# A change to a kernel

A Trainium2 kernel in raw Bass. Each change is traced through the code before it is run; then its result is given, and at the end why.

## The inputs

From the reference program:

~~~python
kernel_name = 'mk_flamingo_gated_d2_seqx_r8_1e4a97'
~~~

The reference program's inputs, by name, type and shape:

~~~text
x: float32 [16, 256, 128]
ctx_1024: float32 [16, 64, 128]
mask_BxS2_if1: int32 [16, 64]
mask_BxS2_ik0: int32 [16, 64]
g_xattn: float32 [2]
g_ffn: float32 [2]
L0_xattn_Wq: float32 [128, 128]
L0_xattn_Wk: float32 [128, 128]
L0_xattn_Wv: float32 [128, 128]
L0_xattn_Wo: float32 [128, 128]
L0_ffn_wqkv: float32 [2, 128, 1536]
L0_ffn_q_scale: float32 [2, 64]
L0_ffn_k_scale: float32 [2, 64]
L0_ffn_wo: float32 [2, 512, 128]
L0_ffn_ln_g: float32 [2, 128]
L0_ffn_ln_b: float32 [2, 128]
L0_ffn_w1: float32 [2, 128, 682]
L0_ffn_b1: float32 [2, 682]
L0_ffn_w2: float32 [2, 341, 128]
L0_ffn_b2: float32 [2, 128]
L1_xattn_Wq: float32 [128, 128]
L1_xattn_bq: float32 [128]
L1_xattn_Wk: float32 [128, 128]
L1_xattn_bk: float32 [128]
L1_xattn_Wv: float32 [128, 128]
L1_xattn_bv: float32 [128]
L1_xattn_Wfc: float32 [128, 128]
L1_xattn_bfc: float32 [128]
L1_ffn_router_w: float32 [8, 128]
L1_ffn_w1: float32 [128, 1536]
L1_ffn_w2: float32 [1536, 128]
~~~

## The kernel

This version passes the check below. Parts that the changes do not touch are left out, as marked.

~~~python
from contextlib import ExitStack
import numpy as np
import concourse.bass as bass
from concourse import mybir
F32 = mybir.dt.float32
F32R = mybir.dt.float32r
BF16 = mybir.dt.bfloat16
I32 = mybir.dt.int32
U32 = mybir.dt.uint32
ALU = mybir.AluOpType
ACT = mybir.ActivationFunctionType
AX_X = mybir.AxisListType.X
P = 128
D = 128
B, S, SC = 16, 256, 64
T = B * S // P
UPS = S // P
# ... lines 18 to 20 left out
LH, LD, WIN = 8, 64, 64
LP = LH // 2
INNER = LH * LD
# ... lines 24 to 29 left out
UNROLL = 4
# ... lines 31 to 33 left out
def position_tables():
    f = np.float32
    half = np.arange(0, LD, 2, dtype=f)
    inv = f(1.0) / np.power(f(10000.0), half / f(LD))
# ... lines 38 to 40 left out
    base = (half + f(0.4 * LD)) / f(1.4 * LD)
# ... lines 42 to 45 left out
    sgn = np.concatenate([-np.ones(LD // 2, f), np.ones(LD // 2, f)])
    c = np.stack([cos * sc * f(QK_SCALE), cos / sc], 1)
    s = np.stack([sin * sc * sgn * f(QK_SCALE), sin / sc * sgn], 1)
    lay = lambda a: a.reshape(UPS, P, 2, LD).transpose(1, 0, 2, 3).reshape(P, -1).astype(f)
    return lay(c), lay(s)
def constants():
# ... lines 52 to 62 left out
    iota = np.broadcast_to(np.arange(E, dtype=f), (P, E))
    c32 = np.concatenate([np.eye(P, dtype=f), own, half, iota, cos, sin, tri, causal], 1)
    x, q = p // WIN, p % WIN
    m = np.zeros((P, UPS, 2, WIN), f)
    k = np.arange(WIN)
    for u in range(UPS):
# ... lines 69 to 77 left out
def after(eng, sem, count):
    if count > 0:
        eng.wait_ge(sem, count)
# ... lines 81 to 83 left out
class Shared:
    def __init__(self, nc, a, out, ctx):
# ... lines 86 to 88 left out
        self.x, self.y, self.y2 = sb("x", T * D), sb("y", T * D), sb("y2", T * D)
# ... lines 90 to 93 left out
        o, nt = P, UPS * 2 * LD
# ... lines 95 to 100 left out
        self.cos_t, self.sin_t = c32[:, o:o + nt], c32[:, o + nt:o + 2 * nt]
        o += 2 * nt
        self.tri, self.causal = c32[:, o:o + P], c32[:, o + P:o + P + SC]
        self.ident16 = c16[:, 0:P]
        self.lmask = c16[:, P:].rearrange("p (u n) -> p u n", u=UPS)
# ... lines 106 to 119 left out
        self.wqkv, self.lwo = sb("wqkv", 3 * INNER), sb("lwo", LP * D)
        self.scl = sb("scl", 4 * LD)
# ... lines 122 to 129 left out
def tok(t, n):
    return t[:, D * n:D * n + D]
# ... lines 132 to 154 left out
def load_attention_weights(sp, g, l):
    a = g.a
    sp.dma_start(g.wqkv[:, :], a["L0_ffn_wqkv"][l]).then_inc(g.s_aw, 16)
    sp.dma_start(g.lwo[:, :].rearrange("p (c d) -> p c d", d=D), a["L0_ffn_wo"][l].rearrange("(c p) d -> p c d", p=P))\
        .then_inc(g.s_aw, 16)
    for i, name in enumerate(("L0_ffn_q_scale", "L0_ffn_k_scale")):
        v = a[name][l]
        sp.dma_start(g.scl[:, LD * i:LD * i + LD], v.partition_broadcast(P)).then_inc(g.s_aw, 16)
        lo = 2 * LD + LD * i
        sp.dma_start(g.scl[:, lo:lo + LD // 2], v[LD // 2:LD].partition_broadcast(P)).then_inc(g.s_aw, 16)
        sp.dma_start(g.scl[:, lo + LD // 2:lo + LD], v[0:LD // 2].partition_broadcast(P)).then_inc(g.s_aw, 16)
# ... lines 166 to 181 left out
class Norm:
# ... lines 183 to 190 left out
    def rstd(self, g, k, t):
        g.wait_ge(self.s_st, 2 * k + 2)
        after(g, self.s_nm, k - 1)
        g.tensor_scalar(t[:, 8:9], t[:, 7:8], 1e-5, None, ALU.add).then_inc(self.s_rs, 1)
        g.wait_ge(self.s_rs, 2 * k + 1)
        g.tensor_tensor(t[:, 9:10], t[:, 8:9], self.g.neg_half, ALU.pow).then_inc(self.s_rs, 1)
    def norm(self, v, k, t, dst, src):
        v.wait_ge(self.s_rs, 2 * k + 2)
        v.tensor_scalar(dst, src, t[:, 6:7], t[:, 9:10], ALU.subtract, ALU.mult).then_inc(self.s_nm, 1)
    def totals(self, k):
        return [(self.s_st, 2 * k), (self.s_rs, 2 * k), (self.s_nm, k)]
class Setup(Phase):
# ... lines 203 to 276 left out
    def small_parts(self, v, l):
        g = self.g
        for i in range(2):
            v.wait_ge(self.s_ks, 2 * l + i + 1)
            low, src = g.kT[l][HALF:P, B * SC * i:B * SC * i + B * SC], self.ps_k[i][HALF:P, :]
            if l:
                v.scalar_tensor_tensor(out=low, in0=src, scalar=g.bk[HALF:P, i:i + 1], in1=low, op0=ALU.add, op1=ALU.subtract)\
                    .then_inc(self.s_kl, 1)
            else:
                v.tensor_tensor(low, src, low, ALU.subtract).then_inc(self.s_kl, 1)
    def vector(self, v):
# ... lines 288 to 293 left out
        for n in range(B):
            v.wait_ge(self.s_vp, n + 1)
            v.tensor_tensor(tok(g.vall[0], n), self.ps_v[n % 4][:, 0:D], g.maskc[:, n:n + 1].broadcast_to([P, D]), ALU.mult)\
                .then_inc(self.s_ve, 1)
            v.tensor_tensor(tok(g.vall[1], n), self.ps_v[n % 4][:, D:2 * D], g.bv[:, :], ALU.add).then_inc(self.s_ve, 1)
            if n in (6, 12):
                self.small_parts(v, n // 12)
        for l in range(2):
            v.tensor_copy(self.maskf[l][:, :], self.maski[l][:, :]).then_inc(self.s_md, 1)
            v.wait_ge(self.s_md, 3 + 2 * l)
            v.tensor_scalar(g.padrow[l][HALF:HALF + 1, :], self.maskf[l][HALF:HALF + 1, :], 0.0, -1e10 * XD ** 0.5 if l else PADDED,
                            ALU.is_equal, ALU.mult).then_inc(self.s_md, 1)
# ... lines 306 to 310 left out
        v.tensor_tensor(kT, kT, self.maskf[1][:, :].unsqueeze(1).broadcast_to([P, 2, B * SC]), ALU.mult).then_inc(self.s_md, 1)
# ... lines 312 to 317 left out
class Cross(Phase):
    def __init__(self, g, first=None):
        super().__init__(g, "x")
        self.signals = first.signals if first else [g.sem(f"x_{i}") for i in (
            "z", "h", "hc", "q", "qc", "kb", "pr", "cr", "qr", "vb", "s", "e", "t", "tc", "o", "oc", "w", "up", "sm",
            "ot", "on", "nt", "nc")]
        self.s_z, self.s_h, self.s_hc, self.s_q, self.s_qc, self.s_kb, self.s_pr, self.s_cr, self.s_qr, self.s_vb, self.s_s, \
            self.s_e, self.s_t, self.s_tc, self.s_o, self.s_oc, self.s_w, self.s_up, self.s_sm, self.s_ot, self.s_on, \
            self.s_nt, self.s_nc = self.signals
        self.ln, self.ly = (first.ln, first.ly) if first else (Norm(g, "x_ln"), Norm(g, "x_ly"))
    def begin(self, l):
        self.room(l)
        self.st, self.st2, self.stat = self.many("st", 2, 16), self.many("st2", 2, 16), self.many("stat", 2, 2 * XH)
        self.h, self.hT = self.many("h", 2, D), self.many("hT", 2, D)
# ... lines 332 to 337 left out
        self.ps_s, self.ps_t = self.bank("ps_s", 2), self.bank("ps_t", 2)
        self.ps_x, self.ps_q, self.ps_o, self.ps_w = (self.bank(f"ps{i}") for i in range(4))
        self.close()
    def totals(self, l):
# ... lines 342 to 344 left out
        done += [(s, k) for s in (self.s_h, self.s_hc, self.s_q, self.s_qc, self.s_qr, self.s_s, self.s_e, self.s_t,
                                  self.s_tc, self.s_o, self.s_oc, self.s_w, self.s_up, self.s_ot, self.s_nt, self.s_nc)]
# ... lines 347 to 353 left out
    def tensor(self, pe, l):
        g, ps_s, ps_t, ps_o, ps_w = self.g, self.ps_s, self.ps_t, self.ps_o, self.ps_w
        for s in range(T + 9):
# ... lines 357 to 365 left out
            if 0 <= n < T:
                k = T * l + n
                pe.wait_ge(self.ln.s_nm, k + 1)
                after(pe, self.s_hc, k)
                pe.transpose(self.ps_x[:, 0:P], self.h[n % 2][:, :], g.ident).then_inc(self.s_h, 1)
            n = s - 3
            if 0 <= n < T:
                k = T * l + n
                pe.wait_ge(self.s_hc, k + 1)
                after(pe, self.s_qc, k)
                after(pe, self.s_qr, k)
                for i in range(2):
                    m = pe.matmul(self.ps_q[:, P * i:P * i + P], g.wq[l][:, P * i:P * i + P], self.hT[n % 2][:, :], start=True, stop=True)
                m.then_inc(self.s_q, 1)
            n = s - 7
            if 0 <= n < T:
                k = T * l + n
                pe.wait_ge(self.s_oc, k + 1)
# ... lines 384 to 387 left out
            if 0 <= n < T:
# ... lines 389 to 396 left out
                for i in range(2):
                    dst, at, half = ps_s[:, 512 * i:512 * i + 512], slice(512 * i, 512 * i + 512), slice(P * i, P * i + P)
                    pe.matmul(dst, self.qhh[n % 2][:, half], self.khl[b % 2][:, at], start=True, stop=False)
                    m = pe.matmul(dst, self.qlm[n % 2][0:rows, half], self.khm[b % 2][0:rows, at], start=False, stop=True)
                m.then_inc(self.s_s, 1)
# ... lines 402 to 408 left out
            if 0 <= n < T:
# ... lines 410 to 414 left out
                m.then_inc(self.s_t, 1)
            n = s - 6
            if 0 <= n < T:
# ... lines 418 to 421 left out
                for pair in range(XP):
                    r, j = divmod(pair, 4)
                    m = pe.matmul(ps_o[32 * j:32 * j + 32, P * r:P * r + P], self.vpair[b % 2][:, 32 * pair:32 * pair + 32],
                                  self.eT[n % 2][:, P * pair:P * pair + P], start=True, stop=True)
                m.then_inc(self.s_o, 1)
    def scalar(self, act, l):
        g, ps_o, ps_w = self.g, self.ps_o, self.ps_w
        for s in range(T + 9):
# ... lines 430 to 434 left out
            if 0 <= n < T:
# ... lines 436 to 438 left out
                act.activation(self.hT[n % 2][:, :], self.ps_x[:, 0:P], ACT.Copy).then_inc(self.s_hc, 1)
            n = s - 3
            if 0 <= n < T:
                k = T * l + n
                act.wait_ge(self.s_q, k + 1)
                after(act, self.s_s, k - 1)
                for i in range(2 if l else 1):
                    at = slice(P * i, P * i + P) if l else slice(0, 2 * P)
                    q = act.activation(self.qhh[n % 2][:, at], self.ps_q[:, at], ACT.Identity, bias=g.bq[:, i:i + 1] if l else 0.0)
                q.then_inc(self.s_qc, 1)
            n = s - 2
            if 0 <= n < T and n % 2 == 0:
                k, b = T * l + n, n // 2
                act.wait_ge(self.s_cr, 4 * (l + 1))
                after(act, self.s_s, k - 2)
                act.activation(self.khm[b % 2][HALF:HALF + 1, :].rearrange("p (h k) -> p h k", k=SC),
                               g.padrow[l][HALF:HALF + 1, SC * b:SC * b + SC].unsqueeze(1).broadcast_to([1, XH, SC]), ACT.Copy)\
                    .then_inc(self.s_pr, 1)
            n = s - 8
            if 0 <= n < T:
# ... lines 459 to 461 left out
                act.activation(self.onT[n % 2][:, :], ps_w[:, P:2 * P], ACT.Copy).then_inc(self.s_nc, 1)
            n = s - 5
            if 0 <= n < T:
                k = T * l + n
                act.wait_ge(self.s_t, k + 1)
                after(act, self.s_o, k - 1)
                act.activation(self.eT[n % 2][:, :], self.ps_t[:, :], ACT.Copy).then_inc(self.s_tc, 1)
            n = s - 6
            if 0 <= n < T:
                k = T * l + n
                act.wait_ge(self.s_o, k + 1)
                after(act, self.s_ot, k - 1)
                act.activation(self.od[n % 2][:, :], ps_o[:, 0:2 * P], ACT.Copy).then_inc(self.s_oc, 1)
    def vector(self, v, l):
        g, ps_s, ps_o, ps_w = self.g, self.ps_s, self.ps_o, self.ps_w
        for t in self.qlm:
            v.tensor_copy(t[HALF:P, :].rearrange("p (i t) -> p i t", i=2), g.tri[HALF:P, :].unsqueeze(1).broadcast_to([HALF, 2, P]))\
                .then_inc(self.s_cr, 1)
        for t in self.khm:
            v.tensor_copy(t[HALF:P, :].rearrange("p (h k) -> p h k", k=SC), g.causal[HALF:P, :].unsqueeze(1).broadcast_to([HALF, XH, SC]))\
                .then_inc(self.s_cr, 1)
        for s in range(T + (9 if l else 11)):
            n = s - 9
            if 0 <= n < T:
                v.wait_ge(self.s_w, T * l + n + 1)
                v.scalar_tensor_tensor(out=tok(g.x, n), in0=ps_w[:, 0:D], scalar=g.tg[:, l:l + 1], in1=tok(g.x, n),
                                       op0=ALU.mult, op1=ALU.add).then_inc(self.s_up, 1)
            n = s - 7
            if 0 <= n < T:
# ... lines 491 to 494 left out
                inv = self.stat[n % 2][:, XH:2 * XH].rearrange("p (r e) -> p r e", e=2)
                v.reciprocal(inv, o4[:, :, 16:18]).then_inc(self.s_on, 1)
                v.wait_ge(self.s_on, 2 * k + 1)
                v.tensor_tensor(self.on[n % 2][:, :].rearrange("p (r e d) -> p r e d", e=2, d=XD),
                                o4[:, :, 0:16].rearrange("p r (e d) -> p r e d", e=2),
                                inv.unsqueeze(3).broadcast_to([P, XP, 2, XD]), ALU.mult).then_inc(self.s_on, 1)
            n = s
            if 0 <= n < T:
                self.ln.stats(v, T * l + n, self.st[n % 2], tok(g.x, n))
            n = s - 1
            if 0 <= n < T:
                after(v, self.s_h, T * l + n - 1)
                self.ln.norm(v, T * l + n, self.st[n % 2], self.h[n % 2][:, :], tok(g.x, n))
            n = s - 3
            if 0 <= n < T:
                k = T * l + n
                v.wait_ge(self.s_qc, k + 1)
                after(v, self.s_s, k - 1)
                up = slice(0, HALF)
                if l:
                    for i in range(2):
                        at = slice(P * i, P * i + P)
                        q = v.scalar_tensor_tensor(out=self.qlm[n % 2][up, at], in0=self.ps_q[up, at], scalar=g.bq[up, i:i + 1],
                                                   in1=self.qhh[n % 2][up, at], op0=ALU.add, op1=ALU.subtract)
                else:
                    q = v.tensor_tensor(self.qlm[n % 2][up, :], self.ps_q[up, 0:2 * P], self.qhh[n % 2][up, :], ALU.subtract)
                q.then_inc(self.s_qr, 1)
            n = s - 11
            if not l and 0 <= n < T:
                self.ly.norm(v, n, self.st2[n % 2], tok(g.y, n), tok(g.x, n))
            n = s - 10
            if not l and 0 <= n < T:
                v.wait_ge(self.s_up, n + 1)
                self.ly.stats(v, n, self.st2[n % 2], tok(g.x, n))
            n = s - 4
            if 0 <= n < T:
                k = T * l + n
                v.wait_ge(self.s_s, k + 1)
                sc = ps_s[:, :].rearrange("p (h k) -> p h k", k=SC)
                v.tensor_reduce(self.stat[n % 2][:, 0:XH], sc, AX_X, ALU.max, negate=True).then_inc(self.s_sm, 1)
                v.wait_ge(self.s_sm, 2 * k + 1)
                after(v, self.s_t, k - 1)
                v.tensor_tensor(self.e[n % 2][:, :].rearrange("p (h k) -> p h k", k=SC), sc,
                                self.stat[n % 2][:, 0:XH].unsqueeze(2).broadcast_to([P, XH, SC]), ALU.add).then_inc(self.s_sm, 1)
    def gpsimd(self, p, l):
# ... lines 540 to 544 left out
        if l:
            for t in self.vpair:
                p.tensor_copy(t[:, :].rearrange("p (r c) -> p r c", c=32)[:, :, 16:18],
                              g.halves.unsqueeze(1).broadcast_to([P, XP, 2])).then_inc(self.s_z, 1)
            p.wait_ge(self.s_z, 6)
        for s in range(T + (4 if l else 10)):
# ... lines 551 to 554 left out
            if 0 <= n < T:
                self.ln.rstd(p, T * l + n, self.st[n % 2])
            n = s - 2
            if 0 <= n < T and n % 2 == 0:
                k, b = T * l + n, n // 2
                after(p, self.s_s, k - 2)
                for blk, rows in ((self.khl, P), (self.khm, HALF)):
                    src = g.kT[l][0:rows, :].rearrange("p (i n) -> p i n", i=2)[:, :, SC * b:SC * b + SC]
                    for i in range(2):
                        m = p.tensor_tensor(blk[b % 2][0:rows, 512 * i:512 * i + 512].rearrange("p (h k) -> p h k", k=SC),
                                            src[:, i, :].unsqueeze(1).broadcast_to([rows, XH // 2, SC]),
                                            g.own[0:rows, :].unsqueeze(2).broadcast_to([rows, XH // 2, SC]), ALU.mult)
# ... lines 567 to 569 left out
            if 0 <= n < T and n % 2 == 0:
                k, b = T * l + n, n // 2
                base = 3 * (T // 2) + 2 * b if l else 3 * b
                after(p, self.s_o, k - 2)
# ... lines 574 to 581 left out
                if not l:
                    p.tensor_tensor(self.vpair[b % 2][:, :].rearrange("p (r c) -> p r c", c=32)[:, :, 16:18],
                                    g.halves.unsqueeze(1).broadcast_to([P, XP, 2]),
                                    g.maskc[:, b:b + 1].unsqueeze(2).broadcast_to([P, XP, 2]), ALU.mult).then_inc(self.s_vb, 1)
def load_shifted(sp, h, s_d, src, n, k):
    r = n % UNROLL
# ... lines 588 to 591 left out
def landed(k):
    return (48 if k % 2 else 32) * (k // UNROLL + 1)
class Local(Phase):
    def __init__(self, g, first=None):
        super().__init__(g, "a")
        self.signals = first.signals if first else [g.sem(f"a_{i}") for i in (
            "tab", "z", "h", "hc", "vc", "t", "kc", "s", "en", "et", "o", "oc", "y", "yc", "qk", "v", "sq", "r", "ss", "n",
            "hr", "wh", "wr", "nq", "qc", "mx", "e", "ec")]
        self.s_tab, self.s_z, self.s_h, self.s_hc, self.s_vc, self.s_t, self.s_kc, self.s_s, self.s_en, self.s_et, self.s_o, \
            self.s_oc, self.s_y, self.s_yc, self.s_qk, self.s_v, self.s_sq, self.s_r, self.s_ss, self.s_n, self.s_hr, \
            self.s_wh, self.s_wr, self.s_nq, self.s_qc, self.s_mx, self.s_e, self.s_ec = self.signals
        self.s_d = first.s_d if first else [g.sem(f"a_d{i}") for i in range(UNROLL)]
        self.s_vx = first.s_vx if first else [g.sem(f"a_vx{i}") for i in range(4)]
    def begin(self, l):
        self.room(l)
        nt = UPS * 2 * LD
        self.rtab = self.sb("rtab", 2 * nt)
        self.h = self.many("h", UNROLL, D)
        self.hT, self.hTr = self.many("hT", UNROLL, D, F32R), self.many("hTr", UNROLL, D, F32R)
        self.wqh, self.wqr = self.sb("wqh", 3 * INNER, F32R), self.sb("wqr", 3 * INNER, F32R)
        self.sq = self.sb("sq", 2 * INNER)
        self.rot, self.rot2 = self.many("rot", 2, 2 * INNER), self.sb("rot2", 2 * INNER)
        self.stat = self.many("stat", 4, 64)
        self.qT = self.many("qT", 2, LP * P)
        self.kTr = self.many("kTr", 2, LP * S)
        self.vt, self.vx = self.many("vt", UNROLL, INNER), self.many("vx", 2, INNER)
        self.e, self.eT = self.many("e", 2, LP * 2 * P), self.many("eT", 2, LP * 2 * P)
        self.oT = self.many("oT", 2, INNER)
        self.ps_qk, self.ps_s, self.ps_t = self.bank("ps_qk", 2), self.bank("ps_s", 2), self.bank("ps_t", 2)
        self.ps_a, self.ps_b = self.bank("ps_a"), self.bank("ps_b")
        self.close()
    def totals(self, l):
        k = T * (l + 1)
        done = [(self.s_tab, 4 * (l + 1)), (self.s_z, 2 * (l + 1)), (self.s_wh, l + 1), (self.s_wr, l + 1), (self.s_qk, 2 * k),
                (self.s_sq, 2 * k), (self.s_r, 4 * k), (self.s_n, 4 * k), (self.s_qc, k), (self.s_mx, 5 * k), (self.s_s, 2 * k),
                (self.s_e, 8 * k), *((x, 4 * k) for x in self.s_vx)]
        done += [(s, landed(k - UNROLL + r)) for r, s in enumerate(self.s_d)]
        return done + [(s, k) for s in (self.s_h, self.s_hc, self.s_vc, self.s_t, self.s_kc, self.s_en, self.s_et,
                                        self.s_o, self.s_oc, self.s_y, self.s_yc, self.s_v, self.s_ss, self.s_hr, self.s_nq,
                                        self.s_ec)]
    def sync(self, sp, l):
        sp.wait_ge(self.s_z, 2 * l + 2)
        for s in range(T + 5):
            n = s
            if 0 <= n < T:
                k = T * l + n
                after(sp, self.s_h, k - UNROLL + 1)
                load_shifted(sp, self.h, self.s_d, self.g.y, n, k)
            n = s - 5
            if 0 <= n < T:
                k, half = T * l + n, slice(0, WIN) if n % 2 else slice(WIN, P)
                sp.wait_ge(self.s_vc, k + 1)
                after(sp, self.s_o, k - 3 if n % 2 else k - 2)
                sp.dma_start(self.vx[n // 2 % 2][half, :], self.vt[n % UNROLL][half, :]).then_inc(self.s_vx[n % 4], 16)
    def project_h(self, pe, dst, n, lo):
        h, hr = self.hT[n % UNROLL], self.hTr[n % UNROLL]
        pe.matmul(dst, h[:, :], self.wqh[:, lo:lo + 512], start=True, stop=False)
        pe.matmul(dst, h[:, :], self.wqr[:, lo:lo + 512], start=False, stop=False)
        return pe.matmul(dst, hr[:, :], self.wqh[:, lo:lo + 512], start=False, stop=True)
    def scores(self, pe, pair, e, x, u, b):
        rows, at = slice(LD * e, LD * e + LD), P * (LP * e + pair)
        ky = self.kTr[b % 2][rows, S * pair:S * pair + S].rearrange("p (w k) -> p w k", k=WIN)
        own, other = local_keys(2 * u + x)
        if other is None:
            ky = ky[:, own:own + 1, :].broadcast_to([LD, 2, WIN])
        elif other < own:
            ky = ky[:, other:own + 1, :][:, ::-1, :]
        else:
            ky = ky[:, own:other + 1, :]
        dst = self.ps_s[WIN * x:WIN * x + WIN, at:at + P].rearrange("p (w k) -> p w k", k=WIN)
        return pe.matmul(dst, self.qT[u][rows, P * pair + WIN * x:P * pair + WIN * x + WIN], ky, start=False, stop=(pair == LP - 1))
    def tensor(self, pe, l):
        g, ps_s, ps_t, ps_a, ps_b = self.g, self.ps_s, self.ps_t, self.ps_a, self.ps_b
        pe.wait_ge(self.s_wh, l + 1)
        pe.wait_ge(self.s_wr, l + 1)
        for s in range(T + 8):
            n = s - 5
            if 0 <= n < T:
                k, u, b = T * l + n, n % 2, n // 2
                pe.wait_ge(self.s_qc, k + 1)
                pe.wait_ge(self.s_kc, k + 1)
                for e in range(2):
                    after(pe, self.s_e, 8 * (k - 1) + 4 * e + 4)
                    pe.matmul(ps_s[:, 512 * e:512 * e + 512], g.ident16, g.lmask[:, u, :].unsqueeze(1).broadcast_to([P, LP, P]),
                              start=True, stop=False)
                    for pair in range(LP):
                        for x in range(2):
                            m = self.scores(pe, pair, e, x, u, b)
                    m.then_inc(self.s_s, 1)
            n = s - 1
            if 0 <= n < T:
                k = T * l + n
                pe.wait_ge(self.s_d[n % UNROLL], landed(k))
                after(pe, self.s_hc, k)
                after(pe, self.s_hr, k)
                after(pe, self.s_yc, k - 7)
                pe.transpose(ps_a[:, 0:P], self.h[n % UNROLL][:, :], g.ident).then_inc(self.s_h, 1)
            n = s - 6
            if 0 <= n < T:
                k = T * l + n
                pe.wait_ge(self.s_en, k + 1)
                pe.wait_ge(self.s_qc, min(k + 2, T * l + T))
                pe.wait_ge(self.s_kc, min(k + 2, T * l + T))
# ... lines 695 to 700 stand in the diff
                pe.wait_ge(self.s_ec, k + 1)
                if u:
                    pe.wait_ge(self.s_vx[n % 4 - 1], 16 * (k // 4 + 1))
                    pe.wait_ge(self.s_vx[n % 4], 16 * (k // 4 + 1))
                after(pe, self.s_oc, k)
                pe.wait_ge(self.s_vc, min(k + 3, T * l + T))
                for pair in range(LP):
                    for x in range(2):
                        vv = self.vx[b % 2] if 2 * u + x == 2 else self.vt[n % UNROLL]
                        for e in range(2):
                            at = P * (LP * e + pair) + WIN * x
                            m = pe.matmul(ps_b[LD * e:LD * e + LD, P * pair + WIN * x:P * pair + WIN * x + WIN],
                                          vv[:, P * pair + LD * e:P * pair + LD * e + LD],
                                          self.eT[u][:, at:at + WIN], start=True, stop=True)
                m.then_inc(self.s_o, 1)
            n = s - 4
            if 0 <= n < T:
                k = T * l + n
                pe.wait_ge(self.s_nq, k + 1)
                after(pe, self.s_ec, k - 1)
                for i in range(2 * LP):
                    if i == LP:
                        pe.wait_ge(self.s_n, 4 * k + 4)
                    m = pe.transpose(ps_t[:, P * i:P * i + P], self.rot[n % 2][:, P * i:P * i + P], g.ident)
                m.then_inc(self.s_t, 1)
            n = s - 2
            if 0 <= n < T:
# ... lines 728 to 748 stand in the diff
                after(pe, self.s_vc, k)
                after(pe, self.s_oc, k - 2)
                self.project_h(pe, ps_b[:, :], n, 1024).then_inc(self.s_v, 1)
    def scalar(self, act, l):
        g, ps_t, ps_b = self.g, self.ps_t, self.ps_b
        act.wait_ge(g.s_aw, g.n_aw * (l + 1))
        act.activation(self.wqh[:, :], g.wqkv[:, :], ACT.Copy).then_inc(self.s_wh, 1)
        for s in range(T + 7):
            n = s - 1
            if 0 <= n < T:
                k = T * l + n
                act.wait_ge(self.s_h, k + 1)
                after(act, self.s_v, k - UNROLL + 1)
                act.activation(self.hT[n % UNROLL][:, :], self.ps_a[:, 0:P], ACT.Copy).then_inc(self.s_hc, 1)
            n = s - 6
            if 0 <= n < T:
                k = T * l + n
                act.wait_ge(self.s_et, k + 1)
                after(act, self.s_o, k - 1)
                act.activation(self.eT[n % 2][:, :], ps_t[:, :], ACT.Copy).then_inc(self.s_ec, 1)
            n = s - 5
            if 0 <= n < T:
                k, stat = T * l + n, self.stat[n % 4]
                after(act, self.s_et, k - 1)
                for e in range(2):
                    act.wait_ge(self.s_mx, 5 * k + 2 * e + 2)
                    for pair in range(LP):
                        i, h = LP * e + pair, 48 + 2 * pair + e
# ... lines 777 to 788 stand in the diff
                act.wait_ge(self.s_t, k + 1)
                after(act, self.s_s, 2 * (k - 1))
                act.activation(self.kTr[b % 2][:, :].rearrange("p (r t) -> p r t", t=S)[:, :, P * u:P * u + P],
                               ps_t[:, 512:1024].rearrange("p (r t) -> p r t", t=P), ACT.Copy).then_inc(self.s_kc, 1)
# ... lines 793 to 798 stand in the diff
            if 0 <= n < T:
                k, u, b = T * l + n, n % 2, n // 2
                act.wait_ge(self.s_v, k + 1)
# ... lines 802 to 807 stand in the diff
        v.wait_ge(g.s_aw, g.n_aw * (l + 1))
        for u in range(UPS):
            for i, src in enumerate((g.cos_t, g.sin_t)):
                w = 2 * LD
                v.tensor_tensor(self.rtab[:, nt * i + w * u:nt * i + w * u + w], src[:, w * u:w * u + w],
                                g.scl[:, w * i:w * i + w], ALU.mult).then_inc(self.s_tab, 1)
        v.wait_ge(self.s_tab, 4 * (l + 1))
        v.wait_ge(self.s_z, 2 * (l + 1))
# ... lines 816 to 833 stand in the diff
                after(v, self.s_n, 4 * (k - 3))
# ... lines 835 to 856 stand in the diff
                k = T * l + n
                v.wait_ge(self.s_t, k + 1)
                after(v, self.s_s, 2 * (k - 1))
                v.tensor_copy(self.qT[n % 2][:, :], ps_t[:, 0:512]).then_inc(self.s_qc, 1)
            n = s - 5
            if 0 <= n < T:
# ... lines 863 to 889 stand in the diff
            p.memset(t[0:1, 64:D], 0.0).then_inc(self.s_z, 1)
        for s in range(T + 5):
# ... lines 892 to 908 stand in the diff
                p.wait_ge(self.s_mx, 5 * k + 5)
# ... lines 910 to 915 stand in the diff
        self.signals = first.signals if first else [g.sem(f"f_{i}") for i in (
            "z", "t", "hc", "g", "a", "y", "yc", "gl", "ac", "up")]
        self.s_z, self.s_t, self.s_hc, self.s_g, self.s_a, self.s_y, self.s_yc, self.s_gl, self.s_ac, self.s_up = self.signals
        self.s_d = first.s_d if first else [g.sem(f"f_d{i}") for i in range(UNROLL)]
        self.ln = first.ln if first else Norm(g, "f_ln")
    def begin(self, l):
        self.room(l)
        self.h, self.hn, self.hT = self.many("h", UNROLL, D), self.many("hn", 2, D), self.many("hT", 2, D)
        self.st = self.many("st", 2, 16)
        self.gl, self.act, self.yo = self.many("gl", 2, 3 * P), self.many("act", 2, 3 * P), self.many("yo", 2, D)
        self.ps_x, self.ps_y = [self.bank(f"ps_x{i}") for i in range(2)], [self.bank(f"ps_y{i}") for i in range(2)]
        self.ps_a, self.ps_g = [self.bank(f"ps_a{i}") for i in range(2)], [self.bank(f"ps_g{i}") for i in range(2)]
        self.close()
    def totals(self, l):
        k = T * (l + 1)
        done = [(self.s_z, 4 * (l + 1)), (self.s_gl, 3 * k), (self.s_ac, 3 * k)] + ([(self.s_up, T)] if l else [])
        done += [(s, landed(k - UNROLL + r)) for r, s in enumerate(self.s_d)]
        done += [(s, k) for s in (self.s_t, self.s_hc, self.s_g, self.s_a, self.s_y, self.s_yc)]
        return done + self.ln.totals(k)
    def sync(self, sp, l):
        sp.wait_ge(self.s_z, 4 * l + 2)
        for n in range(T):
            k = T * l + n
            after(sp, self.ln.s_nm, k - UNROLL + 1)
            load_shifted(sp, self.h, self.s_d, self.g.y2, n, k)
    def tensor(self, pe, l):
        g = self.g
        pe.wait_ge(g.s_mw, g.n_mw * (l + 1))
        for s in range(T + 7):
            n = s - 4
            if 0 <= n < T:
                k, u = T * l + n, n % 2
                pe.wait_ge(self.ln.s_nm, k + 1)
                after(pe, self.s_hc, k - 1)
                pe.transpose(self.ps_x[u][:, 0:P], self.hn[u][:, :], g.ident).then_inc(self.s_t, 1)
            n = s - 7
            if 0 <= n < T:
                k, u = T * l + n, n % 2
                pe.wait_ge(self.s_ac, 3 * k + 3)
                after(pe, self.s_yc, k - 1)
                for c, w in enumerate(HCH):
                    w += c == 2
                    m = pe.matmul(self.ps_y[u][:, 0:D], self.act[u][0:w, P * c:P * c + P], g.mw2[0:w, D * c:D * c + D],
                                  start=(c == 0), stop=(c == 2))
                m.then_inc(self.s_y, 1)
            n = s - 5
            if 0 <= n < T:
                k, u = T * l + n, n % 2
                pe.wait_ge(self.s_hc, k + 1)
                after(pe, self.s_gl, 3 * (k - 1))
                for c, w in enumerate(HCH):
                    m = pe.matmul(self.ps_g[u][0:w, P * c:P * c + P], g.mw1[:, HID + P * c:HID + P * c + w], self.hT[u][:, :],
                                  start=True, stop=True)
                m.then_inc(self.s_g, 1)
                after(pe, self.s_ac, 3 * (k - 1))
                for c, w in enumerate(HCH):
                    m = pe.matmul(self.ps_a[u][0:w, P * c:P * c + P], g.mw1[:, P * c:P * c + w], self.hT[u][:, :],
                                  start=True, stop=True)
                m.then_inc(self.s_a, 1)
    def scalar(self, act, l):
        g = self.g
        act.wait_ge(g.s_mw, g.n_mw * (l + 1))
        for s in range(T + 5):
            n = s - 4
            if 0 <= n < T:
                k, u = T * l + n, n % 2
                act.wait_ge(self.s_t, k + 1)
                after(act, self.s_g, k - 1)
                after(act, self.s_a, k - 1)
                act.activation(self.hT[u][:, :], self.ps_x[u][:, 0:P], ACT.Identity, bias=g.vec[:, 1:2], scale=g.vec[:, 0:1])\
                    .then_inc(self.s_hc, 1)
# ... lines 987 to 994 left out
    def vector(self, v, l):
# ... lines 996 to 998 left out
        for s in range(T + 9):
            n = s - 6
            if 0 <= n < T:
# ... lines 1002 to 1004 left out
                after(v, self.s_y, k - 1)
                for c, w in enumerate(HCH):
                    at = slice(P * c, P * c + P)
                    v.scalar_tensor_tensor(out=self.act[u][0:w, at], in0=self.ps_a[u][0:w, at], scalar=g.vec[0:w, 2 + c:3 + c],
                                           in1=self.gl[u][0:w, at], op0=ALU.add, op1=ALU.mult).then_inc(self.s_ac, 1)
            n = s - 3
            if 0 <= n < T:
                after(v, self.s_t, T * l + n - 1)
                self.ln.norm(v, T * l + n, self.st[n % 2], self.hn[n % 2][:, :], self.h[n % UNROLL][:, :])
            n = s - 9
            if l and 0 <= n < T:
                v.wait_ge(self.s_yc, T + n + 1)
                v.scalar_tensor_tensor(out=tok(g.x, n), in0=self.yo[n % 2][:, :], scalar=g.tg[:, 2:3], in1=tok(g.x, n),
                                       op0=ALU.mult, op1=ALU.add).then_inc(self.s_up, 1)
            n = s - 8
            if 0 <= n < T:
                v.wait_ge(self.s_y, T * l + n + 1)
                if l:
                    after(v, self.s_up, n - 1)
                dst = self.yo[n % 2][:, :] if l else tok(g.y, n)
                v.tensor_tensor(dst, self.ps_y[n % 2][:, 0:D], tok(g.y2, n), ALU.add).then_inc(self.s_yc, 1)
            n = s - 2
            if 0 <= n < T:
                k = T * l + n
                v.wait_ge(self.s_d[n % UNROLL], landed(k))
                self.ln.stats(v, k, self.st[n % 2], self.h[n % UNROLL][:, :])
    def gpsimd(self, p, l):
        for t in self.h[::UPS]:
# ... lines 1033 to 1035 left out
        for n in range(T):
            self.ln.rstd(p, T * l + n, self.st[n % 2])
class Experts(Phase):
    def __init__(self, g):
        super().__init__(g, "m")
        self.s_t, self.s_hc, self.s_r, self.s_p, self.s_y, self.s_up, self.s_h, self.s_re, self.s_sq, self.s_top, self.s_comb, \
            self.s_yw, self.s_out = (g.sem(f"m_{i}") for i in (
                "t", "hc", "r", "p", "y", "up", "h", "re", "sq", "top", "comb", "yw", "out"))
        self.ln = Norm(g, "m_ln")
        self.room()
        self.h, self.hT, self.st = self.many("h", 2, D), self.many("hT", 2, D), self.many("st", 2, 16)
# ... lines 1047 to 1051 left out
    def sync(self, sp):
        g = self.g
        for n in range(T):
            sp.wait_ge(self.s_up, n + 1)
            sp.dma_start(g.out.rearrange("b s d -> (b s) d")[P * n:P * n + P, :], tok(g.x, n)).then_inc(self.s_out, 16)
        sp.wait_ge(self.s_out, 16 * T)
    def tensor(self, pe):
        g = self.g
        pe.wait_ge(g.s_ew, 48)
        for s in range(T + 4):
            n = s - 2
            if 0 <= n < T:
                pe.wait_ge(self.ln.s_nm, n + 1)
                after(pe, self.s_hc, n)
                pe.transpose(self.ps_x[:, 0:P], self.h[n % 2][:, :], g.ident).then_inc(self.s_t, 1)
            n = s - 3
            if 0 <= n < T:
                pe.wait_ge(self.s_hc, n + 1)
                after(pe, self.s_p, n)
                pe.matmul(self.ps_r[:, 0:E], self.hT[n % 2][:, :], g.rw[:, :], start=True, stop=True).then_inc(self.s_r, 1)
                for b in range(CH // 4):
                    after(pe, self.s_re, 3 * (n - 1) + b + 1)
                    for i in range(4):
                        c = 4 * b + i
                        m = pe.matmul(self.ps_h[b][:, P * i:P * i + P], g.w1[:, P * c:P * c + P], self.hT[n % 2][:, :],
# ... lines 1077 to 1079 left out
            if 0 <= n < T:
                pe.wait_ge(self.s_sq, 3 * n + 3)
# ... lines 1082 to 1088 left out
                m.then_inc(self.s_y, 1)
    def scalar(self, act):
        for s in range(T + 3):
            n = s - 2
            if 0 <= n < T:
                act.wait_ge(self.s_t, n + 1)
                after(act, self.s_r, n - 1)
                after(act, self.s_h, 3 * (n - 1))
                act.activation(self.hT[n % 2][:, :], self.ps_x[:, 0:P], ACT.Copy).then_inc(self.s_hc, 1)
            n = s - 3
            if 0 <= n < T:
                up = self.up[n % 2]
                act.wait_ge(self.s_r, n + 1)
                after(act, self.s_top, 6 * (n - 1))
                act.activation(self.rt[n % 2][:, 0:E], self.ps_r[:, 0:E], ACT.Sigmoid).then_inc(self.s_p, 1)
                after(act, self.s_y, n - 1)
# ... lines 1105 to 1107 left out
                for b in range(CH // 4):
                    act.wait_ge(self.s_re, 3 * n + b + 1)
                    r = up[:, 512 * b:512 * b + 512]
                    act.activation(r, r, ACT.Square).then_inc(self.s_sq, 1)
    def vector(self, v):
        g = self.g
        for s in range(T + 5):
# ... lines 1115 to 1117 left out
            if later:
                v.wait_ge(self.s_comb, 4 * n + 4)
                v.wait_ge(self.s_y, n + 1)
                v.tensor_tensor(self.yw[n % 2][:, :].rearrange("p (e d) -> p e d", d=D),
                                self.ps_y[:, :].rearrange("p (e d) -> p e d", d=D),
                                rt[:, 40:48].unsqueeze(2).broadcast_to([P, E, D]), ALU.mult).then_inc(self.s_yw, 1)
# ... lines 1124 to 1127 left out
            if s < T:
                self.ln.stats(v, s, self.st[s % 2], tok(g.x, s))
# ... lines 1130 to 1132 left out
            if later:
                v.wait_ge(self.s_yw, 2 * n + 1)
                v.reduce_sum(self.ys[n % 2][:, :], self.yw[n % 2][:, :].rearrange("p (e d) -> p d e", d=D), axis=AX_X)\
# ... lines 1136 to 1139 left out
            if 0 <= s - 1 < T:
                m = s - 1
                after(v, self.s_t, m - 1)
                self.ln.norm(v, m, self.st[m % 2], self.h[m % 2][:, :], tok(g.x, m))
            if top:
                v.wait_ge(self.s_top, 6 * i + 3)
                v.tensor_tensor(t[:, 18:19], t[:, 8:9], t[:, 9:10], ALU.add).then_inc(self.s_top, 1)
            if later:
                v.wait_ge(self.s_yw, 2 * n + 2)
                v.scalar_tensor_tensor(out=tok(g.x, n), in0=self.ys[n % 2][:, :], scalar=g.tg[:, 3:4], in1=tok(g.x, n),
                                       op0=ALU.mult, op1=ALU.add).then_inc(self.s_up, 1)
            if top:
                v.wait_ge(self.s_top, 6 * i + 4)
                v.tensor_scalar(t[:, 18:19], t[:, 18:19], 1e-20, None, ALU.add).then_inc(self.s_top, 1)
                v.wait_ge(self.s_top, 6 * i + 5)
                v.reciprocal(t[:, 19:20], t[:, 18:19]).then_inc(self.s_top, 1)
    def gpsimd(self, p):
        g = self.g
        for s in range(T + 4):
            if s < T:
                self.ln.rstd(p, s, self.st[s % 2])
            n = s - 4
            if 0 <= n < T:
                t = self.rt[n % 2]
                p.wait_ge(self.s_top, 6 * n + 6)
                p.tensor_scalar(t[:, 20:22], t[:, 8:10], t[:, 19:20], None, ALU.mult).then_inc(self.s_comb, 1)
                p.wait_ge(self.s_comb, 4 * n + 1)
                p.tensor_scalar(t[:, 24:32], g.iota, t[:, 16:17], t[:, 20:21], ALU.is_equal, ALU.mult).then_inc(self.s_comb, 1)
                p.wait_ge(self.s_comb, 4 * n + 2)
                p.tensor_scalar(t[:, 32:40], g.iota, t[:, 17:18], t[:, 21:22], ALU.is_equal, ALU.mult).then_inc(self.s_comb, 1)
                p.wait_ge(self.s_comb, 4 * n + 3)
                p.tensor_tensor(t[:, 40:48], t[:, 24:32], t[:, 32:40], ALU.add).then_inc(self.s_comb, 1)
# ... lines 1172 to 1297 left out
~~~

## The check

Each version is built for the chip and then run in the instruction-level simulator with its race detector on. The run must end, and the outputs must be finite and agree with the reference within bounds. A version can fail by a data race, a semaphore race, a deadlock, NaN or inf, wrong values, a read of memory that it has not written, or a refusal by the build. The simulator fills memory that was never written with NaN and refuses most reads of bytes that still belong to an earlier tile. The race detector takes semaphore waits and drains, with what follows from them, as order. Queue order serves between TensorE's matmuls and transposes, except in the row-tile case below; on another engine it does not order a compute instruction's write after an earlier compute instruction's read, whatever the distance. It also counts as data races, when nothing orders them, two engines on one PSUM bank and 32-partition quadrant, reads included; two matmuls from different row tiles of one tiling mode into one bank and quadrant; and two Pool instructions in which different Q7 cores both read or both write the same 16 partitions, the cores being counted from each operand's start partition. A wait on an engine's compute instruction covers its earlier compute instructions. Most reads of SBUF or PSUM bytes last written under another tensor's name are refused, padding included.

## Change 1, to the kernel above

~~~diff
--- before.py
+++ after.py
@@ -695,6 +695,17 @@
                 for i in range(2 * LP):
                     m = pe.transpose(ps_t[:, P * i:P * i + P], self.e[n % 2][:, P * i:P * i + P], g.ident)
                 m.then_inc(self.s_et, 1)
+            n = s - 8
+            if 0 <= n < T:
+                k = T * l + n
+                pe.wait_ge(self.s_oc, k + 1)
+                after(pe, self.s_yc, k)
+                pe.wait_ge(self.s_hc, min(k + 8, T * l + T))
+                pe.wait_ge(self.s_hr, min(k + 8, T * l + T))
+                for pair in range(LP):
+                    m = pe.matmul(ps_a[:, 0:D], self.oT[n % 2][:, P * pair:P * pair + P], g.lwo[:, D * pair:D * pair + D],
+                                  start=(pair == 0), stop=(pair == LP - 1))
+                m.then_inc(self.s_y, 1)
             n = s - 7
             if 0 <= n < T:
                 k, u, b = T * l + n, n % 2, n // 2
@@ -728,21 +739,10 @@
                 k = T * l + n
                 pe.wait_ge(self.s_hc, k + 1)
                 pe.wait_ge(self.s_hr, k + 1)
-                after(pe, self.s_r, 4 * k)
-                after(pe, self.s_sq, 2 * k)
                 for i in range(2):
+                    after(pe, self.s_sq, 2 * (k - 1) + i + 1)
+                    after(pe, self.s_r, 4 * (k - 1) + 2 * i + 2)
                     self.project_h(pe, self.ps_qk[:, 512 * i:512 * i + 512], n, 512 * i).then_inc(self.s_qk, 1)
-            n = s - 8
-            if 0 <= n < T:
-                k = T * l + n
-                pe.wait_ge(self.s_oc, k + 1)
-                after(pe, self.s_yc, k)
-                pe.wait_ge(self.s_hc, min(k + 8, T * l + T))
-                pe.wait_ge(self.s_hr, min(k + 8, T * l + T))
-                for pair in range(LP):
-                    m = pe.matmul(ps_a[:, 0:D], self.oT[n % 2][:, P * pair:P * pair + P], g.lwo[:, D * pair:D * pair + D],
-                                  start=(pair == 0), stop=(pair == LP - 1))
-                m.then_inc(self.s_y, 1)
             n = s - 4
             if 0 <= n < T:
                 k = T * l + n
@@ -777,12 +777,12 @@
                         act.activation(self.e[n % 2][:, P * i:P * i + P], self.ps_s[:, P * i:P * i + P], ACT.Exp,
                                        bias=stat[:, 24 + i:25 + i], scale=stat[:, h:h + 1], accum_out=stat[:, 8 + i:9 + i])\
                             .then_inc(self.s_e, 1)
-            n = s - 2
-            if 0 <= n < T:
-                k = T * l + n
-                after(act, self.s_ss, k)
-                act.wait_ge(self.s_qk, 2 * k + 1)
-                act.activation(self.sq[:, 0:INNER], self.ps_qk[:, 0:INNER], ACT.Square).then_inc(self.s_sq, 1)
+            n = s - 7
+            if 0 <= n < T:
+                k = T * l + n
+                act.wait_ge(self.s_o, k + 1)
+                after(act, self.s_y, k - 1)
+                act.activation(self.oT[n % 2][:, :], ps_b[:, :], ACT.Copy).then_inc(self.s_oc, 1)
             n = s - 4
             if 0 <= n < T:
                 k, u, b = T * l + n, n % 2, n // 2
@@ -793,6 +793,12 @@
             n = s - 2
             if 0 <= n < T:
                 k = T * l + n
+                after(act, self.s_ss, k)
+                act.wait_ge(self.s_qk, 2 * k + 1)
+                act.activation(self.sq[:, 0:INNER], self.ps_qk[:, 0:INNER], ACT.Square).then_inc(self.s_sq, 1)
+            n = s - 2
+            if 0 <= n < T:
+                k = T * l + n
                 act.wait_ge(self.s_qk, 2 * k + 2)
                 act.activation(self.sq[:, INNER:], self.ps_qk[:, INNER:], ACT.Square).then_inc(self.s_sq, 1)
             n = s - 4
@@ -802,6 +808,34 @@
                 after(act, self.s_o, k - 3)
                 after(act, self.s_vx[n % 4], 16 * (k // 4))
                 act.activation(self.vt[n % UNROLL][:, :], ps_b[:, :], ACT.Copy).then_inc(self.s_vc, 1)
+    def maxima(self, v, l, n, e):
+        if 0 <= n < T:
+            k, st = T * l + n, self.stat[n % 4]
+            v.wait_ge(self.s_s, 2 * k + e + 1)
+            v.tensor_reduce(st[:, 4 * e:4 * e + 4], self.ps_s[:, 512 * e:512 * e + 512].rearrange("p (r k) -> p r k", k=P), AX_X,
+                            ALU.max, negate=True).then_inc(self.s_mx, 1)
+            v.wait_ge(self.s_mx, 5 * k + 2 * e + 1)
+            v.wait_ge(self.s_n, 4 * k + 2)
+            v.tensor_tensor(st[:, 24 + 4 * e:28 + 4 * e], st[:, 4 * e:4 * e + 4],
+                            st[:, 48:56].rearrange("p (r e) -> p e r", e=2)[:, e, :], ALU.mult).then_inc(self.s_mx, 1)
+    def rotate(self, v, l, n, i):
+        if 0 <= n < T:
+            k, u, nt = T * l + n, n % 2, UPS * 2 * LD
+            if i:
+                after(v, self.s_n, 4 * (k - 1) + 3)
+            else:
+                after(v, self.s_nq, k)
+            after(v, self.s_t, k - 1)
+            v.wait_ge(self.s_sq, 2 * k + i + 1)
+            at = slice(INNER * i, INNER * i + INNER)
+            qk, out1, out2 = (t[:, at].rearrange("p (h d) -> p h d", d=LD) for t in (self.ps_qk, self.rot[u], self.rot2))
+            lo = 2 * LD * u + LD * i
+            cos_, sin_ = self.rtab[:, lo:lo + LD], self.rtab[:, nt + lo:nt + lo + LD]
+            v.tensor_tensor(out1, qk, cos_.unsqueeze(1).broadcast_to([P, LH, LD]), ALU.mult).then_inc(self.s_r, 1)
+            swapped = qk.rearrange("p h (o d) -> p h o d", o=2)[:, :, ::-1, :]
+            v.tensor_tensor(out2.rearrange("p h (o d) -> p h o d", o=2), swapped,
+                            sin_.rearrange("p (o d) -> p o d", o=2).unsqueeze(1).broadcast_to([P, LH, 2, LD // 2]), ALU.mult)\
+                .then_inc(self.s_r, 1)
     def vector(self, v, l):
         g, ps_s, ps_t, ps_qk = self.g, self.ps_s, self.ps_t, self.ps_qk
         nt = UPS * 2 * LD
@@ -816,18 +850,14 @@
         v.wait_ge(self.s_wh, l + 1)
         v.tensor_tensor(self.wqr[:, :], g.wqkv[:, :], self.wqh[:, :], ALU.subtract).then_inc(self.s_wr, 1)
         for s in range(T + 8):
-            n = s - 5
-            if 0 <= n < T:
-                k, st = T * l + n, self.stat[n % 4]
-                for e in range(2):
-                    v.wait_ge(self.s_s, 2 * k + e + 1)
-                    v.tensor_reduce(st[:, 4 * e:4 * e + 4], ps_s[:, 512 * e:512 * e + 512].rearrange("p (r k) -> p r k", k=P), AX_X,
-                                    ALU.max, negate=True).then_inc(self.s_mx, 1)
-                    v.wait_ge(self.s_mx, 5 * k + 2 * e + 1)
-                    if e == 0:
-                        v.wait_ge(self.s_n, 4 * k + 3)
-                    v.tensor_tensor(st[:, 24 + 4 * e:28 + 4 * e], st[:, 4 * e:4 * e + 4],
-                                    st[:, 48:56].rearrange("p (r e) -> p e r", e=2)[:, e, :], ALU.mult).then_inc(self.s_mx, 1)
+            self.rotate(v, l, s - 3, 0)
+            self.maxima(v, l, s - 5, 0)
+            n = s - 1
+            if 0 <= n < T:
+                k, r = T * l + n, n % UNROLL
+                v.wait_ge(self.s_hc, k + 1)
+                after(v, self.s_v, k - UNROLL + 1)
+                v.tensor_tensor(self.hTr[r][:, :], self.ps_a[:, 0:P], self.hT[r][:, :], ALU.subtract).then_inc(self.s_hr, 1)
             n = s - 3
             if 0 <= n < T:
                 k = T * l + n
@@ -835,22 +865,16 @@
                 v.wait_ge(self.s_sq, 2 * k + 2)
                 v.reduce_sum(self.stat[n % 4][:, 32:48], self.sq[:, :].rearrange("p (h d) -> p h d", d=LD), axis=AX_X)\
                     .then_inc(self.s_ss, 1)
-            n = s - 1
-            if 0 <= n < T:
-                k, r = T * l + n, n % UNROLL
-                v.wait_ge(self.s_hc, k + 1)
-                after(v, self.s_v, k - UNROLL + 1)
-                v.tensor_tensor(self.hTr[r][:, :], self.ps_a[:, 0:P], self.hT[r][:, :], ALU.subtract).then_inc(self.s_hr, 1)
-            n = s - 7
-            if 0 <= n < T:
-                k = T * l + n
-                v.wait_ge(self.s_o, k + 1)
-                after(v, self.s_y, k - 1)
-                v.tensor_copy(self.oT[n % 2][:, :], self.ps_b[:, :]).then_inc(self.s_oc, 1)
+            self.maxima(v, l, s - 5, 1)
+            self.rotate(v, l, s - 3, 1)
+            n = s - 8
+            if 0 <= n < T:
+                v.wait_ge(self.s_y, T * l + n + 1)
+                v.tensor_tensor(tok(g.y2, n), self.ps_a[:, 0:D], tok(g.y, n), ALU.add).then_inc(self.s_yc, 1)
             n = s - 3
             if 0 <= n < T:
                 k, r = T * l + n, self.rot[n % 2][:, 0:INNER]
-                v.wait_ge(self.s_r, 4 * k + 4)
+                v.wait_ge(self.s_r, 4 * k + 2)
                 v.tensor_tensor(r, r, self.rot2[:, 0:INNER], ALU.add).then_inc(self.s_nq, 1)
             n = s - 4
             if 0 <= n < T:
@@ -863,27 +887,6 @@
                 k, stat = T * l + n, self.stat[n % 4]
                 v.wait_ge(self.s_e, 8 * k + 8)
                 v.reciprocal(stat[:, 16:24], stat[:, 8:16]).then_inc(self.s_mx, 1)
-            n = s - 2
-            if 0 <= n < T:
-                k, u = T * l + n, n % 2
-                after(v, self.s_n, 4 * (k - 1) + 1)
-                after(v, self.s_nq, k)
-                after(v, self.s_t, k - 1)
-                for i in range(2):
-                    v.wait_ge(self.s_sq, 2 * k + i + 1)
-                    at = slice(INNER * i, INNER * i + INNER)
-                    qk, out1, out2 = (t[:, at].rearrange("p (h d) -> p h d", d=LD) for t in (ps_qk, self.rot[u], self.rot2))
-                    lo = 2 * LD * u + LD * i
-                    cos_, sin_ = self.rtab[:, lo:lo + LD], self.rtab[:, nt + lo:nt + lo + LD]
-                    v.tensor_tensor(out1, qk, cos_.unsqueeze(1).broadcast_to([P, LH, LD]), ALU.mult).then_inc(self.s_r, 1)
-                    swapped = qk.rearrange("p h (o d) -> p h o d", o=2)[:, :, ::-1, :]
-                    v.tensor_tensor(out2.rearrange("p h (o d) -> p h o d", o=2), swapped,
-                                    sin_.rearrange("p (o d) -> p o d", o=2).unsqueeze(1).broadcast_to([P, LH, 2, LD // 2]),
-                                    ALU.mult).then_inc(self.s_r, 1)
-            n = s - 8
-            if 0 <= n < T:
-                v.wait_ge(self.s_y, T * l + n + 1)
-                v.tensor_tensor(tok(g.y2, n), self.ps_a[:, 0:D], tok(g.y, n), ALU.add).then_inc(self.s_yc, 1)
     def gpsimd(self, p, l):
         g = self.g
         for t in self.h[::UPS]:
@@ -892,17 +895,11 @@
             n = s - 3
             if 0 <= n < T:
                 k, t = T * l + n, self.stat[n % 4]
-                r = self.rot[n % 2][:, INNER:]
-                p.wait_ge(self.s_r, 4 * k + 4)
-                p.tensor_tensor(r, r, self.rot2[:, INNER:], ALU.add).then_inc(self.s_n, 1)
                 p.wait_ge(self.s_ss, k + 1)
                 after(p, self.s_e, 8 * (k - 3))
                 p.tensor_scalar(t[:, 32:48], t[:, 32:48], 1e-24, None, ALU.max).then_inc(self.s_n, 1)
-                p.wait_ge(self.s_n, 4 * k + 2)
+                p.wait_ge(self.s_n, 4 * k + 1)
                 p.tensor_tensor(t[:, 48:64], t[:, 32:48], g.neg_half.broadcast_to([P, 16]), ALU.pow).then_inc(self.s_n, 1)
-                p.wait_ge(self.s_n, 4 * k + 3)
-                r = r.rearrange("p (h d) -> p h d", d=LD)
-                p.tensor_tensor(r, r, t[:, 56:64].unsqueeze(2).broadcast_to([P, LH, LD]), ALU.mult).then_inc(self.s_n, 1)
             n = s - 5
             if 0 <= n < T:
                 k = T * l + n
@@ -910,6 +907,15 @@
                 e3 = self.e[n % 2][:, :].rearrange("p (r k) -> p r k", k=P)
                 p.tensor_tensor(e3, e3, self.stat[n % 4][:, 16:24].unsqueeze(2).broadcast_to([P, 8, P]), ALU.mult)\
                     .then_inc(self.s_en, 1)
+            n = s - 3
+            if 0 <= n < T:
+                k, t = T * l + n, self.stat[n % 4]
+                r = self.rot[n % 2][:, INNER:]
+                p.wait_ge(self.s_r, 4 * k + 4)
+                p.tensor_tensor(r, r, self.rot2[:, INNER:], ALU.add).then_inc(self.s_n, 1)
+                p.wait_ge(self.s_n, 4 * k + 3)
+                r = r.rearrange("p (h d) -> p h d", d=LD)
+                p.tensor_tensor(r, r, t[:, 56:64].unsqueeze(2).broadcast_to([P, LH, LD]), ALU.mult).then_inc(self.s_n, 1)
 class Mlp(Phase):
     def __init__(self, g, first=None):
         super().__init__(g, "f")
~~~

### Trace

1. Hunks in order.
 - PE: the y block (n=s-8; `ps_a`, `oT`, `s_y`) moves ahead of the o block (n=s-7).
 - PE: the qk projection waits per half on `s_sq` and `s_r` (`ps_qk` banks 0 and 1).
 - ACT: square 0 moves later, next to square 1. The `oT` copy comes in at n=s-7 (`ps_b`, `s_oc`).
 - New helpers `maxima` (`stat`, `ps_s`, `s_mx`, wait `s_n` 4k+2) and `rotate` (`ps_qk`, `rot`, `rot2`, `s_r`).
 - DVE: new order rotate0(s-3), maxima0(s-5), hr(s-1), ss(s-3), maxima1, rotate1, yc(s-8), nq(s-3), qT(s-4), reciprocal(s-5). The `oT` copy goes, rotation moves from s-2 to s-3, and nq waits 4k+2.
 - Pool: max, pow (s_n 4k+1, 4k+2), then en(s-5), then add, mult (4k+3, 4k+4).

2. Loop ranges, T = 16*256/128 = 32. ACT runs `range(T + 7)`, last s=38, and `oT` at n=s-7 reaches 31. DVE and PE run T+8, last s=39, so yc and y at s-8 reach 31. Pool runs T+5, last s=36, and s-5 reaches 31. `rotate` and `maxima` guard with `0 <= n < T`. No tile loses an instruction, so the totals (4k for `s_n` and `s_r`, 5k for `s_mx`, k for `s_oc`) still hold.

3. `ps_a`. Middle trip s=12, l=0: h(11) waits `s_yc` >= 4, so yc(3) is done. Then y(4) waits `s_hc` and `s_hr` >= 12, so both reads of h(11) are over before y writes, and `s_yc` >= 4. The next h(12) at s=13 waits `s_yc` >= 5. First trip s=8: h(7) has count 0 and y(0) waits hc, hr >= 8. Last, s=39: y(31) has min(39, 32) = 32. Bank order holds. Moving y before o changes none of this, as y(4) uses oc >= 5 from ACT's stage 11.

4. `ps_b` and `oT`, now copied by ACT. At s=12, o(5) waits `s_oc` >= 5 (o(4) read) and `s_vc` >= min(8,32), so v(7) is evacuated. ACT's copy of o(5) waits `s_o` >= 6. v(8) then waits `s_oc` >= 6 and `s_vc` >= 8, so the copy of o(5) precedes the overwrite. Buffer reuse: `after(act, self.s_y, k - 1)` with k=5 gives `s_y` >= 4, so y(3), the last reader of oT[1], is done. y(5) waits `s_oc` >= 6. An ACT copy from PSUM to fp32 SBUF is legal. Did anything lean on DVE's removed wait on `s_o`? The vx DMA, eT and vt writes each carry their own `s_o` wait, so nothing printed did.

5. `ps_qk`. For tile k, half i, PE waits `s_sq` >= 2(k-1)+i+1 and `s_r` >= 4(k-1)+2i+2. At k=10: half 0 needs sq 19 and r 38; half 1 needs sq 20 and r 40. The r order is rotate0 (two increments), then rotate1 (two), and sq order is square 0 then square 1, so each count names the same half of tile 9. At k=0 all counts are at most 0. DVE reads a bank only after `s_sq` 2k+i+1, so it does not meet ACT there; `reduce_sum` reads SBUF. PE may write bank 0 while DVE reads bank 1: different banks, which the Trainium skill's PSUM page allows.

6. `rot` and `rot2`. rotate0(k) writes rot2's low half: `s_nq` >= k means nq(k-1) has read it. rotate1(k) writes the high half: `s_n` >= 4(k-1)+3 is the add of k-1 under the new Pool numbering (max 1, pow 2, add 3), the only reader. At k=0 this is -1 and is skipped. Both wait `s_t` >= k-1, so t(k-2), the last reader of rot[u], is done; it followed nq and the mult through `s_nq` k+1 and `s_n` 4k+4. Is nq's shorter wait 4k+2 enough? It touches only the low halves, both written by rotate0. The Pool add on the high half waits 4k+4. Closed.

7. `stat`. `maxima` reads 48:56, written by pow at 4k+2, and waits 4k+2. The mult waits 4k+3, which covers pow's 56:64 and the add's rot half. Reuse after four tiles: pow(k) overwrites 48:64, read by exp(k-4) and maxima(k-4); Pool's `after(p, self.s_e, 8 * (k - 3))` covers the exps, and those waited on `s_mx`. Pool's own mult(k-4) read 56:64, and Pool queue order does not cover a write after a read. But ss(k) on DVE waits `s_n` >= 4(k-3), which includes mult(k-4), and Pool waits `s_ss` >= k+1. For 0:8, maxima(k) follows the reciprocal of k-4, which waited `s_e`, and the exps waited on the multiplies that read 0:8. 24:32 closes by the same `s_e` wait.

8. `sq`. Square 0 waits `s_ss` >= k, so ss(k-1) has read both halves. Square 1 is issued behind that wait on ACT. ss(k) waits `s_sq` 2k+2. Closed.

9. Same-bank readers of `ps_s`. The exps of half e wait `s_mx` 5k+2e+2, so after the reduce of that bank. maxima1 reads bank 1 while ACT may be on bank 0. The next scores wait `s_e` 8(k-1)+4e+4. The s_mx order is 2, 2, 1 per tile: maxima0, maxima1, and the reciprocal at the end of the stage.

10. Deadlock, stage s=12.
 - DVE: rotate0(9) needs sq(9), made in ACT stage 11, and t(7), PE stage 11. maxima0(7) needs scores(7), first in PE's stage, and pow(7), Pool stage 10. hr(11) needs hc(11), first on ACT, after h(11). ss(9) and maxima1(7) use sq(9) and scores(7). rotate1(9) needs the add of 8, Pool stage 11. yc(4) needs y(4).
 - PE: et(6) needs en(6), Pool stage 11, and qc, kc >= 8 from stage 11. y(4) needs oc(4) from stage 11 and hr(11), which DVE issues before yc. o(5) needs vc(7) and ec(5), both from stage 11. t(8) needs nq(8), mult(8) from stage 11 and ec(6), second on ACT. qk(10) needs rotate1(9), issued before DVE waits on y or t. v(8) needs oc(5).
 - ACT: hc(11), ec(6), exp(7) after maxima1(7), oT(5) after o(5), kT(8) after t(8), squares(10) after qk(10) and ss(9), vc(8). Each waits only on what lies earlier.
 - Pool: en(7) waits the reciprocal(7), last on DVE. That needs exp(7) and follows qT(8), which needs t(8). None of these wants add(9), which follows en(7) and feeds rotate1(10) in stage 13.
 No cycle.

11. Suspicion: does placing en(s-5) before add(s-3) stall stage 13? rotate1(10) there needs add(9), which needs en(7) done and r(9) = 40 counted, all from stage 12. PE t(9) at stage 13 needs mult(9) too. Closed.

12. Names: `rotate` defines `u`, `nt`, `at` itself; `maxima` uses `self.ps_s`. Operands are the old ones, each DVE instruction with at most one PSUM tensor input. The multiplies in `rotate` take `qk` from PSUM and the table from SBUF.

13. No fault was found. The riskiest new access is rotate1 writing rot2's high half while Pool's add now runs late in the stage; `after(v, self.s_n, 4 * (k - 1) + 3)` closes it. Next is ACT's `ps_b` read, closed by v's wait on `s_oc` k-2. The forecast is a pass, with the left-out helper code as the remaining doubt.

Verdict before the run: it passes the check (chance of passing: 91 in 100).

### Result

The version passed the check.

## Why change 1 passed

A near version deadlocked:

~~~text
DeadlockException: Deadlock detected!
simulate(): machine quiescent with 26 timeline(s) still parked — deadlock:
  Core 0: PE waits for DVE, DVE waits for PE.
  Core 0: PE is stuck at I-2856 (Matmult, kernel.py:706): a_hr (Sem164) is 7 and must be >= 8. DVE I-18271 (TensorTensor, kernel.py:873) would add 1, but comes 2 instructions after I-18268, where DVE is stuck; 56 more instructions would add to it.
  Core 0: DVE is stuck at I-18
~~~

From that version to this one:

~~~diff
--- before.py
+++ after.py
@@ -853,4 +853,10 @@
             self.rotate(v, l, s - 3, 0)
             self.maxima(v, l, s - 5, 0)
+            n = s - 1
+            if 0 <= n < T:
+                k, r = T * l + n, n % UNROLL
+                v.wait_ge(self.s_hc, k + 1)
+                after(v, self.s_v, k - UNROLL + 1)
+                v.tensor_tensor(self.hTr[r][:, :], self.ps_a[:, 0:P], self.hT[r][:, :], ALU.subtract).then_inc(self.s_hr, 1)
             n = s - 3
             if 0 <= n < T:
@@ -866,10 +872,4 @@
                 v.wait_ge(self.s_y, T * l + n + 1)
                 v.tensor_tensor(tok(g.y2, n), self.ps_a[:, 0:D], tok(g.y, n), ALU.add).then_inc(self.s_yc, 1)
-            n = s - 1
-            if 0 <= n < T:
-                k, r = T * l + n, n % UNROLL
-                v.wait_ge(self.s_hc, k + 1)
-                after(v, self.s_v, k - UNROLL + 1)
-                v.tensor_tensor(self.hTr[r][:, :], self.ps_a[:, 0:P], self.hT[r][:, :], ALU.subtract).then_inc(self.s_hr, 1)
             n = s - 3
             if 0 <= n < T:
~~~

The easiest break is the loop between PE and DVE in one `Local` stage. Before it writes `ps_a`, y(k) on PE runs `pe.wait_ge(self.s_hr, min(k + 8, T * l + T))`. At s=8, l=0, k=0 that needs 8, so hr(7), the `hTr` subtraction with n = s-1, must run in the same stage. On DVE, yc(0) waits `v.wait_ge(self.s_y, T * l + n + 1)`, that is 1, which only y(0) supplies. The hr block must therefore precede yc in DVE's program. This version issues hr directly after `self.maxima(v, l, s - 5, 0)`, well before yc.

The near version put hr behind yc. Its run stopped as this predicts: the PE Matmult found `a_hr` at 7 and needed 8, and the supplier, DVE I-18271, came 2 instructions after I-18268, where DVE was stuck. The printed message breaks off there, but its first line says that DVE waits for PE. Of DVE's waits on PE ahead of hr(7), scores(3) for the maxima and t(3) for the rotations come before y(0) on PE, so only yc(0)'s wait on `s_y` can be the stuck one. The rule comes from the code and the message: an engine stuck at one instruction does not reach a later increment on its own stream. Before the change, hr stood ahead of yc as well, since yc closed DVE's stage.

The trace in hindsight. The forecast was right. Step 10 decided it: y(4) needs "hr(11), which DVE issues before yc" is exactly the order that the near version broke; at the first trip the pair is y(0) and hr(7). Step 3 counted the same wait for the bank, with 12 at s=12 and 8 at s=8. Step 13 ranked the `rot2` write as riskiest and did not name this order, though step 10 had closed it. The pass settles step 11's suspicion about Pool's order and step 13's doubt over left-out helper code, as far as the simulator goes. Whether a chip runs the kernel cleanly is not run.

To carry over. When blocks are reordered inside a software-pipelined stage, take each cross-engine wait that needs an increment from the same stage. Check that the supplier does not stand behind a wait on the waiter's own result, starting at the first trip where the count is reached.
